# A change to a kernel

A Trainium2 kernel in raw Bass. Each change is traced through the code before it is run; then its result is given, and at the end why.

## The inputs

From the reference program:

~~~python
kernel_name = 'mk_cond_resid_d4_seqx_r8_f3dd64'
~~~

The reference program's inputs, by name, type and shape:

~~~text
x: float32 [32, 32, 128]
condB_zX: float32 [32]
condB_zY: float32 [32]
condB_zR: float32 [32]
itok_B_0_7: int32 [32]
itok_B_0_2: int32 [32]
L1_cond_weight: float32 [8, 128, 128]
L1_cond_bias: float32 [8, 128]
L2_cond_wi: float32 [512, 128]
L2_cond_wo: float32 [128, 512]
L2_cond_common_wi_a: float32 [16, 128]
L2_cond_common_wi_b: float32 [512, 16]
L2_cond_common_wo_a: float32 [16, 512]
L2_cond_common_wo_b: float32 [128, 16]
L2_cond_experts_wi_a: float32 [8, 16, 128]
L2_cond_experts_wi_b: float32 [8, 512, 16]
L2_cond_experts_wo_a: float32 [8, 16, 512]
L2_cond_experts_wo_b: float32 [8, 128, 16]
L3_cond_W1: float32 [128, 32]
L3_cond_b1: float32 [32]
L3_cond_v: float32 [32]
~~~

## The kernel

This version passes the check below.

~~~python
import concourse.bass as bass
from concourse import mybir
from contextlib import ExitStack
F32 = mybir.dt.float32
F32R = mybir.dt.float32r
I32 = mybir.dt.int32
ALU = mybir.AluOpType
ACT = mybir.ActivationFunctionType
AX = mybir.AxisListType
B, S, D = 32, 32, 128
E, R, F, A = 8, 16, 512, 32
P = 128
Q = P // S
G = B // Q
NC = 2
GC = G // NC
T = GC * P
NU = 4
GU = G // NU
BU = B // NU
TU = T * NC // NU
K = F // P
ROWS = 32
HELP = 3
WORD = 8
ALPHA = 2.0
NEG = -1e30
def columns(**widths):
    at, out = 0, {}
    for name, n in widths.items():
        out[name] = slice(at, at + n)
        at += n
    return out, at
PARTS = [(0, BU), (BU, BU), (2 * BU, 2 * BU)]
WARM = 7
IDS, N_IDS = columns(subject=B, mask=G, power=B)
FIRST, N_FIRST = columns(zX=B, zY=B, zR=B, row=1, expert=1, second=D)
SUBJECT, N_SUBJECT = columns(w=E * D, ident=P)
COMMON, N_COMMON = columns(wi_a=D, wi_b=F, wo_a=F, wo_b=D, bias=D)
W_IN, N_IN = columns(a=E * R, base=F)
W_OUT, N_OUT = columns(base=K * D, a=K * E * R, b=D)
POOL, N_POOL = columns(w1=A, v=P, b1=1, penalty=3 * S, count=3)
SEMAPHORES = [
    "d_x0", "d_ids", "d_common", "d_x1", "d_wout", "d_pool", "res_ready", "d_out", "grow_ready", "rest_ready",
    "x1_ready", "x1b_ready", "et_zeroed", "d_first", "centre_ready", "d_win", "a1h_ready", "a1l_ready",
    "bias_ready", "d_bin", "b1h_ready", "b1l_ready", "a2h_ready", "a2l_ready", "type_ready", "pen_part_ready",
    "pen_sum_ready", "pen_ready", "wb_ready", "y_done", "y_ready", "x2_ready", "x2h_ready", "low_ready",
    "lowh_ready", "hid_done", "hh_ready", "attn_done", "attn_ready", "x3n_done", "x3n_ready", "sd_ready",
    "e_ready", "d_wsub", "warm_ready", "words_ready", "wi_ready", "wih_ready", "wo_ready", "woh_ready",
    "near_ready", "along_ready", "second_done", "across_ready", "react_ready", "sums_ready", "yt_done",
    "x2l_ready", "low_done", "lowl_ready", "hl_ready", "mid_done", "mid_ready", "out_done", "x3_ready",
    "score_done", "smax_ready", "et_ready", "esum_ready", "den_ready", "rden_ready", "pooled_done",
    "zeros_ready", "centre_t_ready", "prod_ready", "hot_ready", "wi_done", "bias_done", "expert_ready", "wb_helped",
    "wil_ready", "wo_done", "wol_ready", "cnt_part_ready", "cnt_sum_ready", "cnt_ready",
]
def program(nc, ids, first, x_t, w_subject, common, w_in, b_in, w_out, pool_in, out):
    with ExitStack() as ctx:
        def sb(name, shape, dt=F32):
            return ctx.enter_context(nc.sbuf_tensor(name, shape, dt))
        def sem(name):
            return ctx.enter_context(nc.semaphore(name))
        ids_sb = sb("ids_sb", [P, N_IDS], I32)
        first_sb = sb("first_sb", [P, N_FIRST])
        x = sb("x", [P, B, S])
        wsub = sb("wsub", [P, N_SUBJECT])
        com = sb("com", [ROWS, N_COMMON])
        win = sb("win", [P, N_IN])
        bin_ = sb("bin_", [P, F])
        wout = sb("wout", [P, N_OUT])
        pin = sb("pin", [P, N_POOL])
        ident = wsub[:, SUBJECT["ident"]]
        zX, zY, zR = (first_sb[:, FIRST[n]] for n in ("zX", "zY", "zR"))
        warm = sb("warm", [P, 1])
        warmed = sb("warmed", [P, 1])
        zeros = sb("zeros", [P, T])
        centre_t = sb("centre_t", [P, B])
        centre = sb("centre", [P, B])
        near = sb("near", [P, B, S])
        along = sb("along", [P, B, S])
        grow = sb("grow", [P, B, S])
        rest = sb("rest", [P, B, S])
        react = sb("react", [P, B, S])
        across = sb("across", [P, B, S])
        sums = sb("sums", [P, B, S])
        x1 = sb("x1", [P, B, S])
        prod = sb("prod", [1, B])
        words = sb("words", [1, B // WORD], I32)
        hot = sb("hot", [ROWS, B])
        expert = sb("expert", [P, B])
        bias = sb("bias", [P, B])
        wb = sb("wb", [P, B, D])
        x1b = sb("x1b", [P, B, S])
        y = sb("y", [P, G, D])
        x2 = sb("x2", [P, NC * T])
        x2h = sb("x2h", [P, NC * T], F32R)
        x2l = sb("x2l", [P, NC * T], F32R)
        a1h, a1l = sb("a1h", [P, E * R], F32R), sb("a1l", [P, E * R], F32R)
        b1h, b1l = sb("b1h", [P, F], F32R), sb("b1l", [P, F], F32R)
        wi, wih, wil = sb("wi", [P, F]), sb("wih", [P, F], F32R), sb("wil", [P, F], F32R)
        wo, woh, wol = sb("wo", [P, K * D]), sb("woh", [P, K * D], F32R), sb("wol", [P, K * D], F32R)
        a2h, a2l = sb("a2h", [P, K * E * R], F32R), sb("a2l", [P, K * E * R], F32R)
        low, lowh, lowl = sb("low", [P, NC * T]), sb("lowh", [P, NC * T], F32R), sb("lowl", [P, NC * T], F32R)
        hh, hl = sb("hh", [P, NC, K, T], F32R), sb("hl", [P, NC, K, T], F32R)
        mid = sb("mid", [P, NC * T])
        x3 = sb("x3", [P, NC * T])
        is_type = sb("is_type", [P, 2, G])
        pen_part = sb("pen_part", [P, 2, G, S])
        pen_sum = sb("pen_sum", [P, G, S])
        pen = sb("pen", [P, G, S])
        cnt_part = sb("cnt_part", [P, 2, G])
        cnt_sum = sb("cnt_sum", [P, G])
        cnt = sb("cnt", [P, G])
        attn = sb("attn", [P, G, S])
        smax = sb("smax", [P, G])
        sd = sb("sd", [P, G, S])
        e = sb("e", [P, G, S])
        esum = sb("esum", [P, G])
        den = sb("den", [P, G])
        rden = sb("rden", [P, G])
        et = sb("et", [P, G, Q, S])
        x3n = sb("x3n", [P, G, D])
        res = sb("res", [P, G, D])
        bank = [ctx.enter_context(nc.psum_tensor(f"bank{i}", [P, T], F32)) for i in range(8)]
        PS_DIFF = [bank[0], bank[1], bank[5]]
        PS_YT = [bank[0], bank[1], bank[0], bank[1]]
        PS_Y = [bank[2], bank[3], bank[3], bank[3]]
        PS_HID = [bank[i] for i in (4, 2, 5, 1, 4, 2, 5, 4)]
        PS_LOW = [bank[6], bank[3]]
        PS_WARM, PS_WI, PS_WO, PS_BIAS = bank[5], bank[4], bank[7], bank[6]
        STEPS = [dict(g0=0, n=GC, out=bank[7], mid=bank[6], attn=bank[0], turn=bank[1], score=bank[3], pool=bank[2]),
                 dict(g0=GC, n=GC // 2, out=bank[7], mid=bank[6], attn=bank[0], turn=bank[1], score=bank[5],
                      pool=bank[0]),
                 dict(g0=GC + GC // 2, n=GC // 2, out=bank[4], mid=bank[2], attn=bank[3], turn=bank[6], score=bank[7],
                      pool=bank[3])]
        s = {n: sem(n) for n in SEMAPHORES}
        block = ctx.enter_context(nc.Block())
        def bcast(ap, axis, shape):
            return ap.unsqueeze(axis).to_broadcast(shape)
        def over_batch(ap):
            return bcast(ap, 2, [P, ap.shape[1], S])
        def by_batch(ap):
            return ap.rearrange("p (b s) -> p b s", s=S)
        def f32(ap):
            return ap.bitcast(F32)
        def batches(u):
            return slice(BU * u, BU * (u + 1))
        def part(i):
            return slice(PARTS[i][0], PARTS[i][0] + PARTS[i][1])
        def tokens(u):
            return slice(TU * u, TU * (u + 1))
        def tiles(step):
            return slice(step["g0"], step["g0"] + step["n"])
        def step_tokens(step):
            return slice(P * step["g0"], P * (step["g0"] + step["n"]))
        def load_words(engine, w0, w1):
            engine.wait_ge(s["words_ready"], 1)
            return nc.values_load_multi_w_load_instructions(
                words[0:1, w0:w1], engines=(engine.engine,), min_val=0, max_val=(E ** WORD - 1) * D)[1]
        def place(engine, word, b):
            return engine.snap((word >> (3 * (b % WORD))) & ((E - 1) * D))
        @block.sync
        def _(sp):
            sp.dma_start(ids_sb[:], ids).then_inc(s["d_ids"], 16)
            sp.dma_start(x[:, 0:B // 2], by_batch(x_t[:, 0:T])).then_inc(s["d_x0"], 16)
            sp.dma_start(com[:], common).then_inc(s["d_common"], 16)
            sp.dma_start(win[:], w_in).then_inc(s["d_win"], 16)
            sp.dma_start(bin_[:], b_in).then_inc(s["d_bin"], 16)
            sp.dma_start(x[:, B // 2:B], by_batch(x_t[:, T:2 * T])).then_inc(s["d_x1"], 16)
            sp.dma_start(wout[:], w_out).then_inc(s["d_wout"], 16)
            sp.dma_start(pin[:], pool_in).then_inc(s["d_pool"], 16)
            for n, step in enumerate(STEPS):
                sp.wait_ge(s["res_ready"], step["g0"] + step["n"])
                sp.dma_start(out[:, tiles(step)], res[:, tiles(step)]).then_inc(s["d_out"], 16)
            sp.wait_ge(s["d_out"], 16 * len(STEPS))
        @block.gpsimd
        def _(pool):
            def rate(i):
                bs = part(i)
                pool.tensor_tensor(grow[:, bs], x[:, bs], over_batch(zR[:, bs]), ALU.mult).then_inc(s["grow_ready"], 1)
                pool.wait_ge(s["grow_ready"], i + 1)
                pool.tensor_tensor(rest[:, bs], over_batch(centre[:, bs]), grow[:, bs], ALU.subtract)\
                    .then_inc(s["rest_ready"], 1)
            def add_bias(i):
                bs = part(i)
                pool.wait_ge(s["x1_ready"], i + 1)
                pool.tensor_tensor(x1b[:, bs], x1[:, bs], over_batch(bias[:, bs]), ALU.add).then_inc(s["x1b_ready"], 1)
            pool.memset(et[:], 0.0).then_inc(s["et_zeroed"], 1)
            (word,) = load_words(pool, 1, 2)
            helped = [(b, place(pool, word, b)) for b in range(2 * BU - HELP, 2 * BU)]
            pool.wait_ge(s["d_first"], 16)
            pool.wait_ge(s["centre_ready"], 1)
            pool.wait_ge(s["d_x0"], 16)
            rate(0)
            rate(1)
            pool.wait_ge(s["d_wsub"], 16)
            for b, at in helped:
                last = pool.tensor_copy(wb[:, b], wsub[:, bass.ds(at, D)])
            last.then_inc(s["wb_helped"], 1)
            pool.wait_ge(s["bias_ready"], 1)
            add_bias(0)
            add_bias(1)
            pool.wait_ge(s["d_win"], 16)
            pool.wait_ge(s["a1h_ready"], 1)
            pool.tensor_tensor(a1l[:], win[:, W_IN["a"]], f32(a1h[:]), ALU.subtract).then_inc(s["a1l_ready"], 1)
            pool.wait_ge(s["wih_ready"], 1)
            pool.tensor_tensor(wil[:], wi[:], f32(wih[:]), ALU.subtract).then_inc(s["wil_ready"], 1)
            pool.wait_ge(s["d_x1"], 16)
            rate(2)
            pool.wait_ge(s["d_bin"], 16)
            pool.wait_ge(s["b1h_ready"], 1)
            pool.tensor_tensor(b1l[:], bin_[:], f32(b1h[:]), ALU.subtract).then_inc(s["b1l_ready"], 1)
            pool.wait_ge(s["d_wout"], 16)
            pool.wait_ge(s["a2h_ready"], 1)
            pool.tensor_tensor(a2l[:], wout[:, W_OUT["a"]], f32(a2h[:]), ALU.subtract).then_inc(s["a2l_ready"], 1)
            pool.wait_ge(s["woh_ready"], 1)
            pool.tensor_tensor(wol[:], wo[:], f32(woh[:]), ALU.subtract).then_inc(s["wol_ready"], 1)
            add_bias(2)
            pool.wait_ge(s["type_ready"], 2)
            pool.wait_ge(s["d_pool"], 16)
            penalty = pin[:, POOL["penalty"]].rearrange("p (k l) -> p k l", k=3)
            for k in range(2):
                pool.tensor_tensor(pen_part[:, k], bcast(penalty[:, k + 1], 1, [P, G, S]),
                                   bcast(is_type[:, k], 2, [P, G, S]), ALU.mult).then_inc(s["pen_part_ready"], 1)
            pool.wait_ge(s["pen_part_ready"], 2)
            pool.tensor_tensor(pen_sum[:], pen_part[:, 0], pen_part[:, 1], ALU.add).then_inc(s["pen_sum_ready"], 1)
            pool.wait_ge(s["pen_sum_ready"], 1)
            pool.tensor_tensor(pen[:], pen_sum[:], bcast(penalty[:, 0], 1, [P, G, S]), ALU.add)\
                .then_inc(s["pen_ready"], 1)
        @block.scalar
        def _(act):
            def gather(b0, b1):
                for b in range(b0, b1):
                    at = place(act, loaded[b // WORD], b)
                    act.copy(wb[:, b], wsub[:, bass.ds(at, D)]).then_inc(s["wb_ready"], 1)
            def copy_y(u):
                act.wait_ge(s["y_done"], u + 1)
                act.copy(y[:, GU * u:GU * (u + 1)], PS_Y[u][:, 0:TU].rearrange("p (g d) -> p g d", g=GU))\
                    .then_inc(s["y_ready"], 1)
            def split_x2(u):
                act.wait_ge(s["x2_ready"], u + 1)
                act.copy(x2h[:, tokens(u)], x2[:, tokens(u)]).then_inc(s["x2h_ready"], 1)
            def split_low(c):
                act.wait_ge(s["low_ready"], c + 1)
                act.copy(lowh[:, T * c:T * (c + 1)], low[:, T * c:T * (c + 1)]).then_inc(s["lowh_ready"], 1)
            def relu(c, k):
                act.wait_ge(s["hid_done"], K * c + k + 1)
                act.activation(hh[:, c, k], PS_HID[K * c + k][:], ACT.Relu).then_inc(s["hh_ready"], 1)
            def tanh(n):
                step = STEPS[n]
                act.wait_ge(s["attn_done"], n + 1)
                act.activation(attn[:, tiles(step)].rearrange("p g l -> p (g l)"), step["attn"][:, 0:S * step["n"]],
                               ACT.Tanh, bias=pin[:, POOL["b1"]]).then_inc(s["attn_ready"], 1)
            def copy_x3n(n):
                step = STEPS[n]
                act.wait_ge(s["x3n_done"], n + 1)
                act.copy(x3n[:, tiles(step)], step["turn"][:, 0:P * step["n"]].rearrange("p (g d) -> p g d", d=D))\
                    .then_inc(s["x3n_ready"], 1)
            def exp(n):
                act.wait_ge(s["sd_ready"], n + 1)
                act.activation(e[:, tiles(STEPS[n])], sd[:, tiles(STEPS[n])], ACT.Exp).then_inc(s["e_ready"], 1)
            act.dma_start(first_sb[:], first).then_inc(s["d_first"], 16)
            act.dma_start(wsub[:], w_subject).then_inc(s["d_wsub"], 16)
            act.wait_ge(s["warm_ready"], 1)
            act.activation(warmed[:], warm[:], ACT.Tanh)
            loaded = load_words(act, 0, NU)
            act.wait_ge(s["d_wsub"], 16)
            gather(0, 2 * BU - HELP)
            copy_y(0)
            act.wait_ge(s["d_win"], 16)
            act.copy(a1h[:], win[:, W_IN["a"]]).then_inc(s["a1h_ready"], 1)
            act.wait_ge(s["wi_ready"], 1)
            act.copy(wih[:], wi[:]).then_inc(s["wih_ready"], 1)
            copy_y(1)
            split_x2(0)
            act.wait_ge(s["d_bin"], 16)
            act.copy(b1h[:], bin_[:]).then_inc(s["b1h_ready"], 1)
            split_x2(1)
            gather(2 * BU, 2 * BU + 3)
            act.wait_ge(s["d_wout"], 16)
            act.copy(a2h[:], wout[:, W_OUT["a"]]).then_inc(s["a2h_ready"], 1)
            act.wait_ge(s["wo_ready"], 1)
            act.copy(woh[:], wo[:]).then_inc(s["woh_ready"], 1)
            split_low(0)
            gather(2 * BU + 3, 3 * BU)
            relu(0, 0)
            relu(0, 1)
            gather(3 * BU, 3 * BU + 4)
            relu(0, 2)
            copy_y(2)
            relu(0, 3)
            gather(3 * BU + 4, 4 * BU)
            split_x2(2)
            copy_y(3)
            split_x2(3)
            split_low(1)
            relu(1, 0)
            relu(1, 1)
            act.wait_ge(s["d_pool"], 16)
            tanh(0)
            relu(1, 2)
            copy_x3n(0)
            relu(1, 3)
            exp(0)
            tanh(1)
            copy_x3n(1)
            exp(1)
            tanh(2)
            copy_x3n(2)
            exp(2)
        @block.vector
        def _(dve):
            def along_sequence(i):
                neighbours(i)
                scale_neighbours(i)
            def neighbours(i):
                bs = part(i)
                dve.tensor_tensor(near[:, bs, 1:S - 1], x[:, bs, 0:S - 2], x[:, bs, 2:S], ALU.add)\
                    .then_inc(s["near_ready"], 1)
                dve.tensor_scalar(near[:, bs, 0:S:S - 1], x[:, bs, 1:S - 1:S - 3], 2.0, None, ALU.mult)\
                    .then_inc(s["near_ready"], 1)
            def scale_neighbours(i):
                bs = part(i)
                dve.wait_ge(s["near_ready"], 2 * (i + 1))
                dve.tensor_tensor(along[:, bs], near[:, bs], over_batch(zY[:, bs]), ALU.mult)\
                    .then_inc(s["along_ready"], 1)
            def scale_second(i):
                bs = part(i)
                dve.wait_ge(s["second_done"], i + 1)
                dve.tensor_tensor(across[:, bs], by_batch(PS_DIFF[i][:, 0:S * PARTS[i][1]]), over_batch(zX[:, bs]),
                                  ALU.mult).then_inc(s["across_ready"], 1)
            def diffuse(i):
                bs = part(i)
                dve.wait_ge(s["rest_ready"], i + 1)
                dve.tensor_tensor(react[:, bs], rest[:, bs], x[:, bs], ALU.mult).then_inc(s["react_ready"], 1)
                dve.wait_ge(s["along_ready"], i + 1)
                dve.wait_ge(s["across_ready"], i + 1)
                dve.tensor_tensor(sums[:, bs], along[:, bs], across[:, bs], ALU.add).then_inc(s["sums_ready"], 1)
                dve.wait_ge(s["sums_ready"], i + 1)
                dve.wait_ge(s["react_ready"], i + 1)
                dve.tensor_tensor(x1[:, bs], sums[:, bs], react[:, bs], ALU.add).then_inc(s["x1_ready"], 1)
            def add_x2(u):
                dve.wait_ge(s["yt_done"], u + 1)
                dve.wait_ge(s["x1b_ready"], min(u, 2) + 1)
                dve.tensor_tensor(by_batch(x2[:, tokens(u)]), by_batch(PS_YT[u][:, 0:TU]), x1b[:, batches(u)], ALU.add)\
                    .then_inc(s["x2_ready"], 1)
            def split_x2(u):
                ts = tokens(u)
                dve.wait_ge(s["x2h_ready"], u + 1)
                dve.tensor_tensor(x2l[:, ts], x2[:, ts], f32(x2h[:, ts]), ALU.subtract).then_inc(s["x2l_ready"], 1)
            def pick_low(c):
                bs = slice(B // NC * c, B // NC * (c + 1))
                dve.wait_ge(s["low_done"], c + 1)
                dve.tensor_tensor(by_batch(low[:, T * c:T * (c + 1)]), by_batch(PS_LOW[c][:]), over_batch(expert[:, bs]),
                                  ALU.mult).then_inc(s["low_ready"], 1)
            def split_low(c):
                ts = slice(T * c, T * (c + 1))
                dve.wait_ge(s["lowh_ready"], c + 1)
                dve.tensor_tensor(lowl[:, ts], low[:, ts], f32(lowh[:, ts]), ALU.subtract).then_inc(s["lowl_ready"], 1)
            def relu_rest(c, k):
                dve.wait_ge(s["hh_ready"], K * c + k + 1)
                dve.scalar_tensor_tensor(out=hl[:, c, k], in0=PS_HID[K * c + k][:], scalar=0.0,
                                         in1=f32(hh[:, c, k]), op0=ALU.max, op1=ALU.subtract).then_inc(s["hl_ready"], 1)
            def pick_mid(n):
                step = STEPS[n]
                bs = slice(Q * step["g0"], Q * (step["g0"] + step["n"]))
                dve.wait_ge(s["mid_done"], n + 1)
                dve.tensor_tensor(by_batch(mid[:, step_tokens(step)]), by_batch(step["mid"][:, 0:P * step["n"]]),
                                  over_batch(expert[:, bs]), ALU.mult).then_inc(s["mid_ready"], 1)
            def add_x3(n):
                step = STEPS[n]
                ts = step_tokens(step)
                dve.wait_ge(s["out_done"], n + 1)
                dve.tensor_tensor(x3[:, ts], step["out"][:, 0:P * step["n"]], x2[:, ts], ALU.add)\
                    .then_inc(s["x3_ready"], 1)
            def softmax(n):
                step = STEPS[n]
                gs, w = tiles(step), step["n"]
                masked = step["score"][:, 0:S * w].rearrange("p (g l) -> p g l", g=w)
                dve.wait_ge(s["score_done"], n + 1)
                dve.tensor_reduce(smax[:, gs], masked, AX.X, ALU.max).then_inc(s["smax_ready"], 1)
                dve.wait_ge(s["smax_ready"], n + 1)
                dve.tensor_tensor(sd[:, gs], masked, bcast(smax[:, gs], 2, [P, w, S]), ALU.subtract)\
                    .then_inc(s["sd_ready"], 1)
            def turn(n):
                gs = tiles(STEPS[n])
                dve.wait_ge(s["e_ready"], n + 1)
                for q in range(Q):
                    qs = slice(S * q, S * (q + 1))
                    last = dve.transpose(et[qs, gs, q, :], e[qs, gs])
                last.then_inc(s["et_ready"], 1)
                dve.tensor_reduce(esum[:, gs], e[:, gs], AX.X, ALU.add).then_inc(s["esum_ready"], 1)
                dve.wait_ge(s["esum_ready"], n + 1)
                dve.tensor_tensor(den[:, gs], esum[:, gs], cnt[:, gs], ALU.mult).then_inc(s["den_ready"], 1)
                dve.wait_ge(s["den_ready"], n + 1)
                dve.reciprocal(rden[:, gs], den[:, gs]).then_inc(s["rden_ready"], 1)
            def finish(n):
                step = STEPS[n]
                dve.wait_ge(s["rden_ready"], n + 1)
                dve.wait_ge(s["pooled_done"], step["g0"] + step["n"])
                dve.wait_ge(s["x3n_ready"], n + 1)
                for i in range(step["n"]):
                    g = step["g0"] + i
                    dve.scalar_tensor_tensor(out=res[:, g], in0=step["pool"][:, P * i:P * (i + 1)],
                                             scalar=rden[:, g:g + 1], in1=x3n[:, g], op0=ALU.mult,
                                             op1=ALU.add).then_inc(s["res_ready"], 1)
            dve.memset(zeros[:], 0.0).then_inc(s["zeros_ready"], 1)
            dve.memset(warm[:], 0.0).then_inc(s["warm_ready"], 1)
            dve.wait_ge(s["d_ids"], 16)
            dve.tensor_tensor(prod[:], ids_sb[0:1, IDS["subject"]], ids_sb[0:1, IDS["power"]], ALU.mult)\
                .then_inc(s["prod_ready"], 1)
            dve.wait_ge(s["prod_ready"], 1)
            with nc.allow_low_precision(reason="multiples of D below 2 ** 24 of it are exact in float32"):
                dve.tensor_reduce(words[:], prod[:].rearrange("p (w k) -> p w k", k=WORD), AX.X, ALU.add)\
                    .then_inc(s["words_ready"], 1)
            dve.wait_ge(s["d_first"], 16)
            dve.tensor_scalar(hot[:], ids_sb[0:ROWS, IDS["subject"]], first_sb[0:ROWS, FIRST["row"]], None, ALU.is_equal)\
                .then_inc(s["hot_ready"], 1)
            dve.scalar_tensor_tensor(out=centre_t[:], in0=zY, scalar=-2.0, in1=zR, op0=ALU.mult, op1=ALU.add)\
                .then_inc(s["centre_t_ready"], 1)
            dve.wait_ge(s["centre_t_ready"], 1)
            dve.tensor_scalar(centre[:], centre_t[:], 1.0, None, ALU.add).then_inc(s["centre_ready"], 1)
            dve.wait_ge(s["d_x0"], 16)
            along_sequence(0)
            neighbours(1)
            scale_second(0)
            diffuse(0)
            dve.wait_ge(s["bias_done"], 1)
            dve.tensor_copy(bias[:], PS_BIAS[:, 0:B]).then_inc(s["bias_ready"], 1)
            scale_neighbours(1)
            scale_second(1)
            diffuse(1)
            dve.wait_ge(s["wi_done"], 1)
            dve.wait_ge(s["d_win"], 16)
            dve.scalar_tensor_tensor(out=wi[:], in0=PS_WI[:], scalar=ALPHA, in1=win[:, W_IN["base"]],
                                     op0=ALU.mult, op1=ALU.add).then_inc(s["wi_ready"], 1)
            dve.wait_ge(s["d_x1"], 16)
            neighbours(2)
            dve.tensor_scalar(expert[:], ids_sb[:, IDS["subject"]], first_sb[:, FIRST["expert"]], ALPHA, ALU.is_equal,
                              ALU.mult).then_inc(s["expert_ready"], 1)
            add_x2(0)
            add_x2(1)
            split_x2(0)
            split_x2(1)
            dve.wait_ge(s["wo_done"], 1)
            dve.wait_ge(s["d_wout"], 16)
            dve.scalar_tensor_tensor(out=wo[:], in0=PS_WO[:], scalar=ALPHA, in1=wout[:, W_OUT["base"]],
                                     op0=ALU.mult, op1=ALU.add).then_inc(s["wo_ready"], 1)
            scale_second(2)
            dve.wait_ge(s["expert_ready"], 1)
            pick_low(0)
            scale_neighbours(2)
            split_low(0)
            diffuse(2)
            relu_rest(0, 0)
            for k in range(2):
                dve.tensor_scalar(is_type[:, k], ids_sb[:, IDS["mask"]], float(k), None, ALU.is_equal)\
                    .then_inc(s["type_ready"], 1)
            relu_rest(0, 1)
            relu_rest(0, 2)
            add_x2(2)
            relu_rest(0, 3)
            split_x2(2)
            add_x2(3)
            split_x2(3)
            count = pin[:, POOL["count"]]
            dve.wait_ge(s["d_pool"], 16)
            dve.wait_ge(s["type_ready"], 2)
            for k in range(2):
                dve.tensor_scalar(cnt_part[:, k], is_type[:, k], count[:, k + 1:k + 2], None, ALU.mult)\
                    .then_inc(s["cnt_part_ready"], 1)
            dve.wait_ge(s["cnt_part_ready"], 2)
            dve.tensor_tensor(cnt_sum[:], cnt_part[:, 0], cnt_part[:, 1], ALU.add).then_inc(s["cnt_sum_ready"], 1)
            dve.wait_ge(s["cnt_sum_ready"], 1)
            dve.tensor_scalar(cnt[:], cnt_sum[:], count[:, 0:1], None, ALU.add).then_inc(s["cnt_ready"], 1)
            pick_mid(0)
            pick_low(1)
            split_low(1)
            add_x3(0)
            relu_rest(1, 0)
            relu_rest(1, 1)
            relu_rest(1, 2)
            softmax(0)
            relu_rest(1, 3)
            dve.wait_ge(s["et_zeroed"], 1)
            dve.wait_ge(s["cnt_ready"], 1)
            turn(0)
            pick_mid(1)
            add_x3(1)
            pick_mid(2)
            softmax(1)
            add_x3(2)
            turn(1)
            finish(0)
            softmax(2)
            finish(1)
            turn(2)
            finish(2)
        @block.tensor
        def _(pe):
            def product(o, wh, wl, vh, vl, start, stop, vl_ready):
                pe.matmul(o, wh, vh, start=start, stop=False)
                pe.matmul(o, wl, vh, start=False, stop=False)
                pe.wait_ge(*vl_ready)
                return pe.matmul(o, wh, vl, start=False, stop=stop)
            def keep_warm(n):
                for _ in range(n):
                    pe.matmul(PS_WARM[:, 0:P], zeros[:, 0:P], zeros[:, 0:P], start=True, stop=True)
            def second_difference(i, h):
                b0 = PARTS[i][0] + BU * h
                return pe.matmul(PS_DIFF[i][:, TU * h:TU * (h + 1)], first_sb[:, FIRST["second"]], x[:, b0:b0 + BU],
                                 start=True, stop=True)
            def common_out(k):
                wo_a = com[:, COMMON["wo_a"]]
                return pe.matmul(PS_WO[:, D * k:D * (k + 1)], wo_a[:, P * k:P * (k + 1)], com[:, COMMON["wo_b"]],
                                 start=True, stop=True)
            def subject(u):
                pe.wait_ge(s["wb_ready"], BU * (u + 1) - (HELP if u else 0))
                pe.wait_ge(s["x1_ready"], min(u, 2) + 1)
                if u >= 2:
                    pe.wait_ge(s["y_ready"], u)
                for g in range(GU):
                    for q in range(Q):
                        b = BU * u + Q * g + q
                        last = pe.matmul(PS_Y[u][S * q:S * (q + 1), D * g:D * (g + 1)], x1[:, b], wb[:, b],
                                         start=True, stop=True)
                last.then_inc(s["y_done"], 1)
            def turn_y(u):
                pe.wait_ge(s["y_ready"], u + 1)
                if PS_YT[u] is PS_HID[K - 1] and u >= 2:
                    pe.wait_ge(s["hl_ready"], K)
                for g in range(GU):
                    last = pe.transpose(PS_YT[u][:, P * g:P * (g + 1)], y[:, GU * u + g], ident)
                last.then_inc(s["yt_done"], 1)
            def chunk(c):
                return slice(T * c, T * (c + 1))
            def of_tokens(u0, u1):
                t0 = T * (TU * u0 // T)
                return slice(TU * u0 - t0, TU * u1 - t0), slice(TU * u0, TU * u1), (s["x2l_ready"], u1)
            def down(u0, u1):
                cols, ts, x2l_ready = of_tokens(u0, u1)
                pe.wait_ge(s["x2h_ready"], u1)
                if u0 >= NU // NC:
                    pe.wait_ge(s["y_ready"], NU)
                return product(PS_LOW[TU * u0 // T][:, cols], a1h[:], a1l[:], x2h[:, ts], x2l[:, ts], True, True,
                               x2l_ready)
            def base(u0, u1, k):
                n = K * (TU * u0 // T) + k
                cols, ts, x2l_ready = of_tokens(u0, u1)
                if n >= K:
                    pe.wait_ge(s["hl_ready"], 1 + max(m for m in range(n) if PS_HID[m] is PS_HID[n]))
                ks = slice(P * k, P * (k + 1))
                product(PS_HID[n][:, cols], wih[:, ks], wil[:, ks], x2h[:, ts], x2l[:, ts], cols.start == 0, False,
                        x2l_ready)
            def lora(c, k):
                pe.wait_ge(s["lowh_ready"], c + 1)
                ks = slice(P * k, P * (k + 1))
                product(PS_HID[K * c + k][:], b1h[:, ks], b1l[:, ks], lowh[:, chunk(c)], lowl[:, chunk(c)],
                        False, True, (s["lowl_ready"], c + 1)).then_inc(s["hid_done"], 1)
            def hidden_columns(n):
                step = STEPS[n]
                c = step["g0"] // GC
                return c, slice(P * (step["g0"] - GC * c), P * (step["g0"] - GC * c + step["n"])), P * step["n"]
            def to_mid(n, k):
                c, cols, w = hidden_columns(n)
                pe.wait_ge(s["hh_ready"], K * c + k + 1)
                ks = slice(P * k, P * (k + 1))
                m = product(STEPS[n]["mid"][:, 0:w], a2h[:, ks], a2l[:, ks], hh[:, c, k, cols], hl[:, c, k, cols],
                            k == 0, k == K - 1, (s["hl_ready"], K * c + k + 1))
                if k == K - 1:
                    m.then_inc(s["mid_done"], 1)
            def to_out(n, k):
                c, cols, w = hidden_columns(n)
                pe.wait_ge(s["hh_ready"], K * c + k + 1)
                ks = slice(P * k, P * (k + 1))
                product(STEPS[n]["out"][:, 0:w], woh[:, ks], wol[:, ks], hh[:, c, k, cols], hl[:, c, k, cols],
                        k == 0, False, (s["hl_ready"], K * c + k + 1))
            def up(n):
                pe.wait_ge(s["mid_ready"], n + 1)
                pe.matmul(STEPS[n]["out"][:, 0:P * STEPS[n]["n"]], wout[:, W_OUT["b"]], mid[:, step_tokens(STEPS[n])],
                          start=False, stop=True).then_inc(s["out_done"], 1)
            def mask(n):
                pe.matmul(STEPS[n]["score"][:, 0:S * STEPS[n]["n"]], ident,
                          pen[:, tiles(STEPS[n])].rearrange("p g l -> p (g l)"), start=True, stop=False)
            def attend(n):
                step = STEPS[n]
                w = S * step["n"]
                pe.wait_ge(s["x3_ready"], n + 1)
                x3v = x3[:, step_tokens(step)].rearrange("p (g q l) -> p q g l", q=Q, l=S)
                for q in range(Q):
                    last = pe.matmul(step["attn"][S * q:S * (q + 1), 0:w], pin[:, POOL["w1"]], x3v[:, q],
                                     start=True, stop=True)
                last.then_inc(s["attn_done"], 1)
                if n:
                    pe.wait_ge(s["x3n_ready"], n)
                for i in range(step["n"]):
                    g = step["g0"] + i
                    last = pe.transpose(step["turn"][:, P * i:P * (i + 1)], x3[:, P * g:P * (g + 1)], ident)
                last.then_inc(s["x3n_done"], 1)
            def score(n):
                step = STEPS[n]
                pe.wait_ge(s["attn_ready"], n + 1)
                pe.matmul(step["score"][:, 0:S * step["n"]], pin[:, POOL["v"]],
                          attn[:, tiles(step)].rearrange("p g l -> p (g l)"), start=False, stop=True)\
                    .then_inc(s["score_done"], 1)
            def pooled(n, i0, i1):
                step = STEPS[n]
                pe.wait_ge(s["et_ready"], n + 1)
                pe.wait_ge(s["x3n_ready"], n + 1)
                for i in range(i0, i1):
                    g = step["g0"] + i
                    pe.matmul(step["pool"][:, P * i:P * (i + 1)], et[:, g].rearrange("p q l -> p (q l)"), x3n[:, g],
                              start=True, stop=True).then_inc(s["pooled_done"], 1)
            pe.wait_ge(s["zeros_ready"], 1)
            keep_warm(WARM)
            pe.wait_ge(s["d_first"], 16)
            pe.wait_ge(s["d_x0"], 16)
            second_difference(0, 0).then_inc(s["second_done"], 1)
            second_difference(1, 0).then_inc(s["second_done"], 1)
            pe.wait_ge(s["d_common"], 16)
            pe.wait_ge(s["hot_ready"], 1)
            pe.matmul(PS_BIAS[:, 0:B], com[:, COMMON["bias"]], hot[:], start=True, stop=True)\
                .then_inc(s["bias_done"], 1)
            pe.matmul(PS_WI[:], com[:, COMMON["wi_a"]], com[:, COMMON["wi_b"]], start=True, stop=True)\
                .then_inc(s["wi_done"], 1)
            common_out(0)
            common_out(1)
            subject(0)
            common_out(2)
            common_out(3).then_inc(s["wo_done"], 1)
            keep_warm(1)
            pe.wait_ge(s["wb_helped"], 1)
            subject(1)
            turn_y(0)
            pe.wait_ge(s["d_x1"], 16)
            second_difference(2, 0)
            turn_y(1)
            second_difference(2, 1).then_inc(s["second_done"], 1)
            pe.wait_ge(s["a1h_ready"], 1)
            pe.wait_ge(s["a1l_ready"], 1)
            pe.wait_ge(s["bias_ready"], 1)
            down(0, 1)
            pe.wait_ge(s["wih_ready"], 1)
            pe.wait_ge(s["wil_ready"], 1)
            base(0, 1, 0)
            base(0, 1, 1)
            down(1, 2).then_inc(s["low_done"], 1)
            base(1, 2, 0)
            base(1, 2, 1)
            pe.wait_ge(s["across_ready"], len(PARTS))
            base(0, 2, 2)
            base(0, 2, 3)
            pe.wait_ge(s["b1h_ready"], 1)
            pe.wait_ge(s["b1l_ready"], 1)
            lora(0, 0)
            lora(0, 1)
            lora(0, 2)
            lora(0, 3)
            subject(2)
            pe.wait_ge(s["a2h_ready"], 1)
            pe.wait_ge(s["a2l_ready"], 1)
            to_mid(0, 0)
            to_mid(0, 1)
            turn_y(2)
            subject(3)
            pe.wait_ge(s["woh_ready"], 1)
            pe.wait_ge(s["wol_ready"], 1)
            to_out(0, 0)
            turn_y(3)
            to_out(0, 1)
            to_mid(0, 2)
            to_out(0, 2)
            to_mid(0, 3)
            down(2, 4).then_inc(s["low_done"], 1)
            to_out(0, 3)
            base(2, 4, 0)
            up(0)
            base(2, 4, 1)
            base(2, 4, 2)
            lora(1, 0)
            lora(1, 1)
            pe.wait_ge(s["d_pool"], 16)
            pe.wait_ge(s["pen_ready"], 1)
            pe.wait_ge(s["low_ready"], NC)
            mask(0)
            attend(0)
            lora(1, 2)
            score(0)
            base(2, 4, 3)
            lora(1, 3)
            for k in range(K - 1):
                to_mid(1, k)
            for k in range(K - 1):
                to_out(1, k)
            to_mid(1, K - 1)
            to_out(1, K - 1)
            for k in range(K):
                to_mid(2, k)
            up(1)
            mask(1)
            for k in range(2):
                to_out(2, k)
            attend(1)
            for k in range(2, K):
                to_out(2, k)
            score(1)
            up(2)
            pe.wait_ge(s["x3_ready"], 2)
            mask(2)
            pooled(0, 0, 2)
            attend(2)
            pooled(0, 2, 4)
            score(2)
            pooled(1, 0, 2)
            pooled(2, 0, 2)
def score_weights(v):
    import numpy as np
    w = np.zeros((P, P), v.dtype)
    for q in range(Q):
        w[A * q:A * (q + 1), S * q:S * (q + 1)] = v[:, None]
    return w
def kernel(x, condB_zX, condB_zY, condB_zR, itok_B_0_7, itok_B_0_2, L1_cond_weight, L1_cond_bias, L2_cond_wi,
           L2_cond_wo, L2_cond_common_wi_a, L2_cond_common_wi_b, L2_cond_common_wo_a, L2_cond_common_wo_b,
           L2_cond_experts_wi_a, L2_cond_experts_wi_b, L2_cond_experts_wo_a, L2_cond_experts_wo_b, L3_cond_W1,
           L3_cond_b1, L3_cond_v):
    import numpy as np
    import concourse.bacc as bacc
    from concourse.bass_utils import run_bass_kernel_spmd
    f32 = np.float32
    def side(*parts):
        return np.concatenate([np.asarray(p) for p in parts], axis=1)
    def everywhere(row):
        return np.tile(np.asarray(row), (P, 1))
    def per_row(a):
        return np.repeat(np.asarray(a).reshape(G, Q).T, S, axis=0)
    row = np.arange(P)
    second = np.zeros((D, D), f32)
    for d in range(D):
        second[d, d] = -2.0
        second[d - 1 if d else d + 1, d] += 1.0
        second[d + 1 if d < D - 1 else d - 1, d] += 1.0
    j, l = np.meshgrid(row % S, np.arange(S), indexing="ij")
    masks = [l != j, l <= j, l >= j]
    penalty = [np.where(m, 0.0, NEG).astype(f32) for m in masks]
    count = [m.sum(1, keepdims=True).astype(f32) for m in masks]
    against = lambda a: [a[0], a[1] - a[0], a[2] - a[0]]
    power = everywhere(D * E ** (np.arange(B) % WORD)).astype(np.int32)
    arrays = {
        "ids": side(everywhere(itok_B_0_7), per_row(itok_B_0_2), power),
        "first": side(everywhere(condB_zX), everywhere(condB_zY), everywhere(condB_zR), row[:, None].astype(f32),
                      (row // R)[:, None].astype(f32), second),
        "x_t": np.asarray(x).transpose(2, 0, 1).reshape(D, B * S),
        "w_subject": side(np.asarray(L1_cond_weight).transpose(2, 0, 1).reshape(D, E * D), np.eye(P, dtype=f32)),
        "common": side(*(np.pad(np.asarray(a), ((0, ROWS - a.shape[0]), (0, 0)))
                         for a in (L2_cond_common_wi_a, np.asarray(L2_cond_common_wi_b).T, L2_cond_common_wo_a,
                                   np.asarray(L2_cond_common_wo_b).T, L1_cond_bias))),
        "w_in": side(np.asarray(L2_cond_experts_wi_a).reshape(E * R, D).T, np.asarray(L2_cond_wi).T),
        "b_in": np.asarray(L2_cond_experts_wi_b).transpose(0, 2, 1).reshape(E * R, F),
        "w_out": side(np.asarray(L2_cond_wo).T.reshape(K, P, D).transpose(1, 0, 2).reshape(P, K * D),
                      np.asarray(L2_cond_experts_wo_a).transpose(2, 0, 1).reshape(K, P, E * R)
                      .transpose(1, 0, 2).reshape(P, K * E * R),
                      np.asarray(L2_cond_experts_wo_b).transpose(0, 2, 1).reshape(E * R, D)),
        "pool_in": side(L3_cond_W1, score_weights(np.asarray(L3_cond_v)), np.tile(np.asarray(L3_cond_b1), Q)[:, None],
                        *against(penalty), *against(count)),
    }
    nc = bacc.Bacc("TRN2", target_bir_lowering=False, num_devices=1)
    args = []
    for name, a in arrays.items():
        a = arrays[name] = np.ascontiguousarray(a)
        args.append(nc.dram_tensor(name, a.shape, mybir.dt.from_np(a.dtype), kind="ExternalInput").ap())
    out = nc.dram_tensor("out", (P, G, D), F32, kind="ExternalOutput").ap()
    program(nc, *args, out)
    got = run_bass_kernel_spmd(nc, [arrays], core_ids=[0]).results[0]["out"]
    return got.reshape(Q, S, G, D).transpose(2, 0, 1, 3).reshape(B, S, D)
~~~

## The check

Each version is built for the chip and then run in the instruction-level simulator with its race detector on. The run must end, and the outputs must be finite and agree with the reference within bounds. A version can fail by a data race, a semaphore race, a deadlock, NaN or inf, wrong values, a read of memory that it has not written, or a refusal by the build. The simulator fills memory that was never written with NaN and refuses most reads of bytes that still belong to an earlier tile.

## Change 1, to the kernel above

~~~diff
--- before.py
+++ after.py
@@ -50,7 +50,7 @@
     "near_ready", "along_ready", "second_done", "across_ready", "react_ready", "sums_ready", "yt_done",
     "x2l_ready", "low_done", "lowl_ready", "hl_ready", "mid_done", "mid_ready", "out_done", "x3_ready",
     "score_done", "smax_ready", "et_ready", "esum_ready", "den_ready", "rden_ready", "pooled_done",
-    "zeros_ready", "centre_t_ready", "prod_ready", "hot_ready", "wi_done", "bias_done", "expert_ready", "wb_helped",
+    "zeros_ready", "centre_t_ready", "prod_ready", "hot_ready", "wi_done", "bias_done", "expert_ready", "scaled_ready", "res_last", "wb_helped",
     "wil_ready", "wo_done", "wol_ready", "cnt_part_ready", "cnt_sum_ready", "cnt_ready",
 ]
 def program(nc, ids, first, x_t, w_subject, common, w_in, b_in, w_out, pool_in, out):
@@ -119,6 +119,7 @@
         rden = sb("rden", [P, G])
         et = sb("et", [P, G, Q, S])
         x3n = sb("x3n", [P, G, D])
+        scaled = sb("scaled", [P, G, D])
         res = sb("res", [P, G, D])
         bank = [ctx.enter_context(nc.psum_tensor(f"bank{i}", [P, T], F32)) for i in range(8)]
         PS_DIFF = [bank[0], bank[1], bank[5]]
@@ -169,7 +170,10 @@
             sp.dma_start(wout[:], w_out).then_inc(s["d_wout"], 16)
             sp.dma_start(pin[:], pool_in).then_inc(s["d_pool"], 16)
             for n, step in enumerate(STEPS):
-                sp.wait_ge(s["res_ready"], step["g0"] + step["n"])
+                if n < len(STEPS) - 1:
+                    sp.wait_ge(s["res_ready"], n + 1)
+                else:
+                    sp.wait_ge(s["res_last"], step["n"])
                 sp.dma_start(out[:, tiles(step)], res[:, tiles(step)]).then_inc(s["d_out"], 16)
             sp.wait_ge(s["d_out"], 16 * len(STEPS))
         @block.gpsimd
@@ -226,6 +230,11 @@
             pool.wait_ge(s["pen_sum_ready"], 1)
             pool.tensor_tensor(pen[:], pen_sum[:], bcast(penalty[:, 0], 1, [P, G, S]), ALU.add)\
                 .then_inc(s["pen_ready"], 1)
+            for n in range(len(STEPS) - 1):
+                gs = tiles(STEPS[n])
+                pool.wait_ge(s["x3n_ready"], n + 1)
+                pool.wait_ge(s["scaled_ready"], gs.stop)
+                pool.tensor_tensor(res[:, gs], scaled[:, gs], x3n[:, gs], ALU.add).then_inc(s["res_ready"], 1)
         @block.scalar
         def _(act):
             def gather(b0, b1):
@@ -258,6 +267,14 @@
             def exp(n):
                 act.wait_ge(s["sd_ready"], n + 1)
                 act.activation(e[:, tiles(STEPS[n])], sd[:, tiles(STEPS[n])], ACT.Exp).then_inc(s["e_ready"], 1)
+            def scale_pooled(n):
+                step = STEPS[n]
+                act.wait_ge(s["rden_ready"], n + 1)
+                for i in range(step["n"]):
+                    g = step["g0"] + i
+                    act.wait_ge(s["pooled_done"], g + 1)
+                    act.activation(scaled[:, g], step["pool"][:, P * i:P * (i + 1)], ACT.Copy, scale=rden[:, g:g + 1])\
+                        .then_inc(s["scaled_ready"], 1)
             act.dma_start(first_sb[:], first).then_inc(s["d_first"], 16)
             act.dma_start(wsub[:], w_subject).then_inc(s["d_wsub"], 16)
             act.wait_ge(s["warm_ready"], 1)
@@ -306,7 +323,9 @@
             exp(1)
             tanh(2)
             copy_x3n(2)
+            scale_pooled(0)
             exp(2)
+            scale_pooled(1)
         @block.vector
         def _(dve):
             def along_sequence(i):
@@ -402,7 +421,7 @@
                     g = step["g0"] + i
                     dve.scalar_tensor_tensor(out=res[:, g], in0=step["pool"][:, P * i:P * (i + 1)],
                                              scalar=rden[:, g:g + 1], in1=x3n[:, g], op0=ALU.mult,
-                                             op1=ALU.add).then_inc(s["res_ready"], 1)
+                                             op1=ALU.add).then_inc(s["res_last"], 1)
             dve.memset(zeros[:], 0.0).then_inc(s["zeros_ready"], 1)
             dve.memset(warm[:], 0.0).then_inc(s["warm_ready"], 1)
             dve.wait_ge(s["d_ids"], 16)
@@ -490,9 +509,7 @@
             softmax(1)
             add_x3(2)
             turn(1)
-            finish(0)
             softmax(2)
-            finish(1)
             turn(2)
             finish(2)
         @block.tensor
~~~

### Trace

1. The diff, hunk by hunk.
 - `SEMAPHORES` gains `scaled_ready` and `res_last`.
 - A new SBUF buffer `scaled` [P, 8, 128] fp32 takes 4096 bytes per partition.
 - SP waits on `res_ready` for 1 and then 2, and on `res_last` for 2.
 - GpSimd gets two adds, `scaled + x3n -> res`, for steps 0 and 1.
 - ScalarE gets `scale_pooled(n)`, which reads `step["pool"]` (bank2 for step 0, bank0 for step 1) and `rden`. It is called as `scale_pooled(0)` before `exp(2)` and as `scale_pooled(1)` after it.
 - VectorE's `finish` now increments `res_last`, and `finish(0)` and `finish(1)` are removed.

2. Space and semaphores. Inputs and constants up to `centre` come to 7024 words. Continuing through x1 gives 15216, wb 19444, x2l 24564, a2l 29940, hl 41204, x3 43252 and res 48196. That is 192784 bytes, and 196880 with `scaled`. The Trainium skill's SBUF page gives about 208 KiB (212992 bytes) usable, so it fits. The list holds roughly a hundred names against the 256 semaphores on the core, of which some are reserved, so two more fit.

3. SP counts. GpSimd is now the only incrementer of `res_ready`, once per step: 1 after groups 0..3, 2 after groups 4..5. SP waits for exactly 1 and then 2. `finish(2)` loops i=0,1, so `res_last` reaches 2 and `step["n"]` is 2. Each count has one incrementing engine, and each value covers precisely the `res` tiles of its DMA. `d_out` still ends at 48.

4. GpSimd adds. The waits are `x3n_ready >= 1, 2` and `scaled_ready >= gs.stop`, which is 4 and then 6. ScalarE increments `scaled_ready` once per group, 4+2, so `scaled[:, 0:4]` and `scaled[:, 4:6]` are written before they are read. All three operands are in SBUF, so the engine's lack of a PSUM port does not matter. `res[:, 6:8]` stays with VectorE, which is disjoint. Nothing here is unordered.

5. Could the new ScalarE order deadlock? `scale_pooled(0)` needs `rden_ready` 1 from `turn(0)` and `pooled_done` up to 4. PE reaches `pooled(0, 2, 4)` after `attend(2)`, which needs `x3_ready` 3 and `x3n_ready` 2. `add_x3(2)` precedes `turn(1)` on VectorE, and `copy_x3n(1)` has been issued earlier on ScalarE. None of these needs `exp(2)`. Then `score(2)` needs `attn_ready` 3, from `tanh(2)`, ahead of the new block. `softmax(2)` leads to `exp(2)`, `e_ready` 3 and `turn(2)`. `scale_pooled(1)` needs `rden_ready` 2 from `turn(1)`, and `pooled_done` 5 and 6, which need `et_ready` 2. There is no cycle.

6. Operands of the new activation. `scale=rden[:, g:g + 1]` is a [128,1] pointer, a form ScalarE takes. The input is PSUM fp32 and the output SBUF fp32, 128 columns each. `rden` for groups 0..3 is complete at `rden_ready` 1, and for 4..5 at 2. Arithmetic is pooled*rden, then + x3n, the same formula as before. Values hold.

7. Removed VectorE blocks. With `finish(0)` went the waits `rden_ready` 1, `pooled_done` 4 and `x3n_ready` 1; with `finish(1)` went 2, 6 and 2. `softmax(2)` reads bank7 under `score_done` 3, and `turn(2)` reads `e` under `e_ready` 3. `finish(2)` waits for 3, 8 and 3. VectorE loses nothing it relied on. The PSUM reads moved to ScalarE, and their waits need comparison with those removed.

8. Bank2 across step 0. The old code said `dve.wait_ge(s["pooled_done"], step["g0"] + step["n"])`, so all four matmuls were complete before any read. The new code says, inside the loop, `act.wait_ge(s["pooled_done"], g + 1)`. The matmuls write `step["pool"][:, P * i:P * (i + 1)]`, that is columns 0:128, 128:256, 256:384 and 384:512 of one 512-word bank, over all 128 partitions.
 - i=0: the wait is for 1. ScalarE has passed `copy_x3n(2)`, whose `x3n_done` 3 implies `attend(2)` and therefore groups 0 and 1. Groups 2 and 3 are issued after `attend(2)`.
 - Is there any edge from the group 2 or 3 matmuls to the ScalarE reads of groups 0 and 1? `rden_ready` 1 comes from `turn(0)`, which does not depend on them. No other wait stands between.
 - i=2: the wait for 3 leaves group 3's write to bank2 open while columns 256:384 are read.
 - i=3: the wait for 4 closes everything.

9. Could PE instead be held until ScalarE has read? `pooled` waits only for `et_ready` and `x3n_ready`; PE never waits on `scaled_ready`. So three of the four reads in step 0 are unordered with a TensorE write into the same bank and quadrants. The columns are disjoint. The Trainium skill's PSUM page says a different address in the same bank and quadrant still collides, raises `PSUM_COLLISION`, and can return wrong data to the reader.

10. Timing makes the overlap plausible. At `x3n_done` 3 PE goes straight to the two fp32 matmuls of groups 2 and 3 while ScalarE copies 256 columns, a few hundred nanoseconds, and then reads bank2. Nothing fixes which ends first.

11. Bank0 in step 1. i=0 waits for `pooled_done` 5 while group 5 writes columns 128:256 of bank0. `exp(2)` depends on `score(2)`, which PE issues before `pooled(1, 0, 2)`, so it orders nothing after group 5. This pair is unordered too, though the softmax and exp delay probably separates it in time. `pooled(2)` uses bank3, untouched by the new reads.

12. Weighing. Counts, space, values and progress close. The fault left is the per-group wait, which lets ScalarE read a bank TensorE is still writing, first in bank2 at groups 0 to 2 and again in bank0 at group 4. No bytes overlap, so the numbers would be right if the detector compared bytes alone; with banks counted, a PSUM bank conflict is expected to be reported first.

Verdict before the run: it fails with a data race (chance of passing: 25 in 100).

### Result

The version failed with a data race.

~~~text
PsumBankConflict: PSUM bank conflict (core 0): Activation READ(bank2) and the earlier PE WRITE(bank2) both use PSUM bank 2, partitions 0-31, and nothing orders them: the earlier instruction is PE instruction #225 and engine Activation is only synchronized with PE instructions through #223.
Prior Instruction I-1078 :  PE Matmult out=[dt.float32@bank2_set+384:[[512, 128], [1, 128]]] in=[dt.float32@x3n_set+384:[[1024, 128], [1, 128]], dt.float32@et_set+384:[[1024, 128], [1, 128]]] start_tensor_calc=True stop_tensor_calc=True tile_size=(128, 128) tile_position=(0, 0)  update:S[pooled_done]++1
Current Instruction I-519 : ACT Activation wait:S[pooled_done]>=1 out=[dt.float32@scaled_set:[[1024, 128], [1, 128]]] in=[dt.float32@bank2_set:[[512, 128], [1, 128]], 0, dt.float32@rden_set:[[8, 128], [1, 1]], 0] func=ActivationFunctionType.Copy  update:S[scaled_ready]++1
~~~

## Trying a fix

Step 8 found it. Activation I-519 carries the `i=0` wait `pooled_done>=1`; PE I-1078, instruction #225, writes group 3 at bank2 word 384, while Activation is synchronized only through #223. `scale_pooled` must wait for the whole step's count before its first read; step 11's bank0 slip is the same.

~~~diff
--- before.py
+++ after.py
@@ -271,7 +271,7 @@
                 step = STEPS[n]
                 act.wait_ge(s["rden_ready"], n + 1)
+                act.wait_ge(s["pooled_done"], step["g0"] + step["n"])
                 for i in range(step["n"]):
                     g = step["g0"] + i
-                    act.wait_ge(s["pooled_done"], g + 1)
                     act.activation(scaled[:, g], step["pool"][:, P * i:P * (i + 1)], ACT.Copy, scale=rden[:, g:g + 1])\
                         .then_inc(s["scaled_ready"], 1)
~~~

The waits become 4 and 6, so every TensorE write to bank2 or bank0 in the step is complete before ScalarE reads that bank. Groups 2 and 3 need neither `exp(2)` nor `scaled_ready`, and groups 4 and 5 follow `score(2)`, so no cycle forms. Increment counts and space stay unchanged. The remaining risk is a fault hidden behind the first report, such as the Copy activation's pointer scale or the new GpSimd adds; their operands and counts look right. Chance of passing: 91 in 100.

The patched version passed the check.

The run passed and confirms that the step-wide counts order the reads and add no deadlock; the patched version was not run on a chip. It cures the fault and gives up only ScalarE's early reads of a bank that is still being filled. Changing the loop's own wait to `step["g0"] + step["n"]` would serve equally. Step 1's half of the wait was not tested alone.

## Why change 1 failed

The rule that decides is by bank and quadrant, not by byte: the Trainium skill's PSUM page says that a different address in the same bank and quadrant still collides. Before the change, `finish` on VectorE waited for `step["g0"] + step["n"]` ahead of its first read, so no TensorE write of the step could still be open. On a chip, accesses that met in time would raise `PSUM_COLLISION`, and the reader would mostly get wrong data.

The trace in hindsight. Steps 8 and 9 decided it and hold: the per-group wait, groups 2 and 3 issued after `attend(2)`, and no PE wait on ScalarE's reads.

One count is loose: step 2 says "roughly a hundred names", but the list holds 86 before the change and 88 after. Its conclusion that they fit stands, and its total of 196880 bytes recounts.

Step 12's doubt whether the detector compares bytes alone is settled: it counts banks. The failing run stopped before step 11's conflict on bank0; in the patched version the wait for 6 precedes both reads there. The pass bears out steps 5 and 6 on progress and on the new activation's operands. Step 10's timing was not measured.

To carry over. When PSUM reads move to another engine and one wait for all producers becomes a wait per slice, list every access by another engine to that bank and quadrant and check that each is ordered, before or after, against every one of those reads, even where columns are disjoint.
